# A change to a kernel

A Trainium2 kernel in raw Bass. Each change is traced through the code before it is run; then its result is given, and at the end why.

## The inputs

From the reference program:

~~~python
kernel_name = 'mk_sandwich_d1_jaxref_r4_6f48b5'
~~~

The reference program's inputs, by name, type and shape:

~~~text
L0_attn_x: float32 [4, 1024, 256]
L0_attn_w1: float32 [256, 256]
L0_attn_w2: float32 [256, 256]
L0_attn_w3: float32 [256, 256]
L0_attn_conv_w: float32 [256, 1, 3]
L0_attn_conv_b: float32 [256]
L0_attn_A_w: float32 [512, 256]
L0_attn_A_b: float32 [512]
L0_attn_B_w: float32 [512, 256]
L0_attn_B_b: float32 [512]
L0_attn_C_w: float32 [256, 512]
L0_attn_C_b: float32 [256]
L0_attn_D_w: float32 [256, 256]
L0_attn_D_b: float32 [256]
L0_attn_dl_w: float32 [512, 256]
L0_attn_dl_b: float32 [512]
L0_ffn_ln_gamma: float32 [256]
L0_ffn_ln_beta: float32 [256]
L0_ffn_router_w: float32 [256, 8]
L0_ffn_gate_up_w: float32 [8, 256, 2048]
L0_ffn_down_w: float32 [8, 1024, 256]
L0_ffn_shared_gate_up_w: float32 [256, 512]
L0_ffn_shared_down_w: float32 [256, 256]
~~~

## The kernel

This version passes the check below. Parts that the changes do not touch are left out, as marked.

~~~python
import concourse.bass as bass
from concourse import mybir
from contextlib import ExitStack
F32 = mybir.dt.float32
F32R = mybir.dt.float32r
I32 = mybir.dt.int32
ALU = mybir.AluOpType
ACT = mybir.ActivationFunctionType
AX = mybir.AxisListType
P = 128
B, L, D, H = 4, 1024, 256, 512
E, F, FS, K = 8, 1024, 256, 2
T = B * L
DC, HC, FC, SC = D // P, H // P, F // P, FS // P
HALF = 512
HT = HALF // P
LT = L // P
# ... lines 18 to 27 left out
F_COLS = RT_AT + DC * E
# ... lines 29 to 36 left out
G = 256
# ... lines 38 to 45 left out
ROW = D + 4
ID, CODE, SECOND, MORE = D, D + 1, D + 2, D + 3
SPARE = E * CAP
WB = E * FC // B
# ... lines 50 to 54 left out
def mixer(nc, x, w_e, w_s, weights, full, consts, shared, xs_dram, x1_dram, acc_dram, fill, vec, ident,
          tok_id, pad, zeros, neg_half, tables, group_expert, group_change, group_row, group_code, out):
    with ExitStack() as ctx:
        def sb(name, shape, dt=F32):
            return ctx.enter_context(nc.sbuf_tensor(name, shape, dt))
        def sem(name):
            return ctx.enter_context(nc.semaphore(name))
        w_both = sb("w_both", [P, 2 * W_COLS + HALF // 8], F32R)
        xs_hi = sb("xs_hi", [P, DC, L], F32R)
        xs_lo = sb("xs_lo", [P, DC, L], F32R)
        h_hi = [sb(f"h_hi{i}", [P, HC, HALF], F32R) for i in range(2)]
        h_lo = [sb(f"h_lo{i}", [P, HC, HALF], F32R) for i in range(2)]
        x_in = sb("x_in", [P, LT, D])
        u = sb("u", [P, DC, L + 2])
        cv = sb("cv", [P, DC, L])
        delta = sb("delta", [P, 2, HALF])
        decay = sb("decay", [P, 2, HALF])
        a_cum = sb("a_cum", [P, HALF])
        bx = sb("bx", [P, HALF])
        h = sb("h", [P, 2, HALF])
        carry_a = sb("carry_a", [P, HC])
        carry_h = sb("carry_h", [P, HC])
        s = sb("s", [P, DC, HALF])
        g = sb("g", [P, DC, HALF])
        xr = sb("xr", [P, HT, D])
        xnt = sb("xnt", [P, XS, DC, HALF])
        w_sh = sb("w_sh", [P, S_COLS])
        n2 = sb("n2", [P, 2, HT, ROW])
# ... lines 83 to 107 left out
        run_flat = sb("run_sum", [P, E * LT])
        count = sb("count", [P, E])
        offset = sb("offset", [P, E])
        before = sb("before", [P, P])
        slot_round = sb("slot_round", [P, LT, K])
        slot_now = sb("slot_now", [P, 2, HT, K], I32)
        e_raw = sb("e_raw", [P, WS, CW])
        e_high = sb("e_high", [P, WS, CW])
        w_full = sb("w_full", [P, F_COLS])
        ones = sb("ones", [P, HALF])
        w_hi, w_lo = w_both[:, 0:W_COLS], w_both[:, W_COLS:2 * W_COLS]
        start_row, limits, number = tables
        star = sb("star", [P, 3], I32)
        star_f, star_top, star_code, star_groups = [sb(f"star_{i}", [P, 1]) for i in ("f", "top", "code", "groups")]
        star_mask = sb("star_mask", [P, E])
        end_row = sb("end_row", [P, E], I32)
        n_all, pairs, kept, groups = [sb(name, [P, E]) for name in ("n_all", "pairs", "kept", "groups")]
        singles, single_end, single_start, single_base = [sb(f"single_{name}", [P, E]) for name in ("count", "end", "start", "base")]
        group_end = sb("group_end", [P, E + 1])
        past, passed = [decay[:, 0, i * 256:i * 256 + NP * E].rearrange("p (g e) -> p g e", e=E) for i in range(2)]
        over = decay[:, 1, 0:E * MAXG].rearrange("p (e j) -> p e j", e=E)
        unused, expert_f, passed_f, row_f, starred = [decay[:, 1, (4 + i) * 48:(4 + i) * 48 + NP] for i in range(5)]
        steady, fresh = [decay[:, 1, (9 + i) * 48:(9 + i) * 48 + NS] for i in range(2)]
        single_ring = [nc.alloc_sbuf_tensor_at(f"single_ring{at}", [P, places, 2 * CW], F32R, offset=at)
                       for at, places in ((XNT_AT, 5), (H_AT, 2), (FULL_AT, 1))]
# ... lines 133 to 139 stand in the diff
        x_loaded = [sem(f"x_loaded{i}") for i in range(2)]
        xr_loaded = sem("xr_loaded")
        x1_stored = sem("x1_stored")
        scattered = [sem(f"scattered{i}") for i in range(2)]
        meta_done = sem("meta_done")
# ... lines 145 to 151 stand in the diff
        a_aggr, d_aggr = sem("a_aggr"), sem("d_aggr")
        root_a, root_d = sem("root_a"), sem("root_d")
        mv_ready, rs_ready, xn_ready = sem("mv_ready"), sem("rs_ready"), sem("xn_ready")
        t1_done, xt_ready = sem("t1_done"), sem("xt_ready")
        u_done, u_copied, cv0_ready, cv_ready = sem("u_done"), sem("u_copied"), sem("cv0_ready"), sem("cv_ready")
        silu_ready, xs_hi_ready, xs_lo_ready = sem("silu_ready"), sem("xs_hi_ready"), sem("xs_lo_ready")
        dl_done, a_done, b_done = sem("dl_done"), sem("a_done"), sem("b_done")
        below_ready, exp_ready, ln_ready = sem("below_ready"), sem("exp_ready"), sem("ln_ready")
        delta_ready, da_ready, abar_ready = sem("delta_ready"), sem("da_ready"), sem("abar_ready")
        acum_ready, bx_ready, h_ready = sem("acum_ready"), sem("bx_ready"), sem("h_ready")
        carried_a, carried_h = sem("carried_a"), sem("carried_h")
        h_hi_ready, h_lo_ready = sem("h_hi_ready"), sem("h_lo_ready")
        s_done, s_ready = sem("s_done"), sem("s_ready")
        g_done, g_ready, z_ready = sem("g_done"), sem("g_ready"), sem("z_ready")
        w3_done = sem("w3_done")
        mv2_ready, rs2_ready, yn_ready = sem("mv2_ready"), sem("rs2_ready"), sem("yn_ready")
        x1_ready, mv3_ready, rs4_ready, n2_ready = sem("x1_ready"), sem("mv3_ready"), sem("rs4_ready"), sem("n2_ready")
        t2_done, xnt_ready, logits_done = sem("t2_done"), sem("xnt_ready"), sem("logits_done")
        shifted, probs_exp, counted = sem("shifted"), sem("probs_exp"), sem("counted")
        counts_done, route_steps, slots_ready = sem("counts_done"), sem("route_steps"), sem("slots_ready")
        e_raw_loaded = [sem(f"e_raw_loaded{i}") for i in range(WS)]
        e_stored = [sem(f"e_split_stored{i}") for i in range(WS)]
        e_hi_made, e_lo_made = sem("e_hi_made"), sem("e_lo_made")
        before_set, before_made = sem("before_set"), sem("before_made")
        star_steps, star_ready, plan_ready = sem("star_steps"), sem("star_ready"), sem("plan_ready")
        def free(engine, what):
            if what == "x_ps":
                engine.wait_ge(yn_ready, 2 * B + 1)
            elif what == "gu_ps":
                engine.wait_ge(s_hid, 4 * B)
            elif what == "down_ps":
                engine.wait_ge(s_out, 4 * B)
                engine.wait_ge(slots_ready, B + 2)
            elif what == "xg":
                engine.wait_ge(s_done, 4 * B + 2)
                engine.wait_ge(cv_ready, 4 * B + 2)
            elif what == "gate":
                engine.wait_ge(xs_lo_ready, 4 * B)
                engine.wait_ge(plan_ready, 1)
            elif what == "tables":
                engine.wait_ge(plan_ready, 2)
            elif what == "x1":
# ... lines 194 to 200 stand in the diff
        quad = lambda v: v.rearrange("p (a b c) -> p a b c", a=2, b=2)
        xs_flat = [flat(v[:, :, :]) for v in (xs_hi, xs_lo)]
        d_base = (FC - 2) * GUW + D_AT
        gu_ring = [w_both[:, f * GUW:(f + 1) * GUW] for f in range(FC - 2)] + [v[:, 0:GUW] for v in xs_flat]
        d_ring = [w_both[:, d_base + f * 2 * D:d_base + (f + 1) * 2 * D] for f in range(FC - 2)]
        d_ring += [v[:, GUW + at:GUW + at + 2 * D] for v, at in zip(xs_flat, (0, D_AT))]
        u_flat, cv_flat, x_flat = flat(u[:, :, :]), flat(cv[:, :, :]), flat(x_in[:, :, :])
        x_home = [flat(v[:, :, :])[:, X_AT:X_AT + 2 * DC * G] for v in h_hi]
        h_home = [flat(v[:, :, :])[:, 0:4 * G] for v in h_lo]
        by_tile = lambda v: v.rearrange("p (t d) -> p t d", d=D)
        acc = [by_tile(flat(xnt[:, k, :, :])) for k in range(XS)] + [by_tile(x_flat[:, k * TC * D:(k + 1) * TC * D]) for k in range(2)]
        acc += [by_tile(flat(s[:, :, :]))]
        x1 = [by_tile(flat(v[:, :, :])[:, k * TC * D:(k + 1) * TC * D]) for v in (e_raw, e_high) for k in range(2)]
        homes = (gu_ring, d_ring, [v[:, :, :] for v in single_ring], quad(u_flat[:, R_AT:R_AT + 2 * GT * ROW]), quad(x_home[0]), quad(x_home[1]),
                 u_flat[:, R_AT + 2 * GT * ROW:R_AT + 2 * GT * ROW + DC * G].rearrange("p (c g) -> p c g", g=G),
                 cv_flat[:, 0:4 * G].rearrange("p (i g) -> p i g", g=G),
                 h_home[0].rearrange("p (i g) -> p i g", g=G), h_home[1].rearrange("p (i g) -> p i g", g=G),
                 quad(cv_flat[:, 4 * G:4 * G + 2 * GT * D]), acc, x1, flat(xr[:, :, :]))
        e_sync, e_gpsimd, e_tensor, e_scalar, e_vector = experts(
            nc, ctx, w_s, xs_dram, acc_dram, x1_dram, out, group_expert, group_change, group_row, group_code, vec, ident, neg_half,
            homes, banks, star, free)
        block = ctx.enter_context(nc.Block())
        raw_w = xnt[:, :, :, :].rearrange("p s c l -> p (s c l)")
        y_n = g[:, :, :].rearrange("p c l -> p (c l)").rearrange("p (t d) -> p t d", d=D)
        LINKS = 17 + 2 * K
        UNITS = [(half, j) for half in range(2) for j in range(HC)]
        NU = len(UNITS)
        xt = cv
# ... lines 229 to 251 stand in the diff
                "b2/0 A5/0 dl6/0 b3/0 A6/0 dl7/0 b4/0 d0.0/0 d0.1/0 b5/0 A7/0 d0.2/0 d0.3/0 b6/0 b7/0 d0.4/0 d0.5/0 t0/1 t1/1 "
                "t2/1 t3/1 u0/1 u1/1 u2/1 u3/1 d1.0/0 d1.1/0 d0.7/0 d1.2/0 d0.8/0 d1.3/0 g0/0 g1/0 d1.4/0 dl0/1 d1.5/0 dl1/1 A0/1 "
                "A1/1 y0/0 dl2/1 y1/0 dl3/1 A2/1 b0/1 dl4/1 d1.7/0 b1/1 A3/1 b2/1 d1.8/0 A4/1 dl5/1 A5/1 dl6/1 b3/1 A6/1 b4/1 "
                "dl7/1 d0.0/1 d0.1/1 A7/1 d0.2/1 b5/1 d0.3/1 d1.9/0 b6/1 d0.4/1 b7/1 d0.5/1 t0/2 t1/2 t2/2 t3/2 u0/2 u1/2 u2/2 "
                "u3/2 d1.0/1 d1.11/0 g0/1 d1.1/1 g1/1 d1.2/1 d1.3/1 dl0/2 dl1/2 d1.4/1 d1.5/1 A0/2 y0/1 A1/2 dl2/2 y1/1 dl3/2 "
                "A2/2 b0/2 dl4/2 b1/2 A3/2 dl5/2 d0.7/1 A4/2 b2/2 d0.8/1 dl6/2 A5/2 A6/2 b3/2 dl7/2 d1.7/1 b4/2 A7/2 d0.0/2 "
                "d0.1/2 b5/2 d1.8/1 d0.2/2 d0.3/2 b6/2 d1.9/1 d0.4/2 b7/2 d0.5/2 t0/3 t1/3 t2/3 t3/3 u0/3 u1/3 u2/3 u3/3 d1.0/2 "
                "g0/2 d1.1/2 d1.11/1 g1/2 d1.2/2 d1.3/2 dl0/3 A0/3 dl1/3 y0/2 d1.4/2 d1.5/2 y1/2 A1/3 dl2/3 b0/3 dl3/3 b1/3 A2/3 "
                "dl4/3 d0.7/2 A3/3 dl5/3 A4/3 dl6/3 b2/3 A5/3 d0.8/2 A6/3 b3/3 dl7/3 d1.7/2 d1.8/2 A7/3 b4/3 d1.9/2 b5/3 d0.0/3 "
                "b6/3 d0.1/3 d0.2/3 d0.3/3 d1.11/2 b7/3 d0.4/3 d0.5/3 g0/3 g1/3 g0/4 d1.0/3 d1.1/3 y0/3 d1.2/3 d1.3/3 g1/4 d1.4/3 "
                "d1.5/3 d0.7/3 y1/3 d0.8/3 g0/5 d0.9/3 g1/5 y0/4 g0/6 y1/4 d0.11/3 x0/3 g1/6 d1.7/3 x1/3 d1.8/3 y0/5 d1.9/3 y1/5 "
                "g0/7 d1.11/3 g1/7 y0/6 y1/6 y0/7 y1/7",
            "scalar":
                "p0/0 N0/0 N1/0 t0/0 t1/0 t2/0 p1/0 t3/0 p2/0 u0/0 w0/0 w1/0 u1/0 u2/0 u3/0 c0/0 c1/0 p3/0 w2/0 S0/0 S1/0 r0/0 "
                "r1/0 c2/0 c3/0 w3/0 p4/0 S2/0 be0/0 S3/0 exp0/0 ln0/0 be1/0 exp1/0 ln1/0 r2/0 r3/0 abar0/0 w4/0 be2/0 exp2/0 "
                "be3/0 abar1/0 exp3/0 ln2/0 ln3/0 w5/0 hi0/0 w6/0 be4/0 abar2/0 exp4/0 abar3/0 ln4/0 w7/0 be5/0 exp5/0 be6/0 "
                "abar4/0 hi1/0 exp6/0 ln5/0 hi2/0 ln6/0 hi3/0 w8/0 abar5/0 w9/0 be7/0 exp7/0 ln7/0 abar6/0 d0.0/0 w10/0 d0.1/0 "
                "hi4/0 N0/1 d0.2/0 d0.3/0 w11/0 abar7/0 N1/1 hi5/0 t0/1 t1/1 w12/0 t2/1 t3/1 hi6/0 hi7/0 d0.6/0 u0/1 u1/1 u2/1 "
                "u3/1 w13/0 c0/1 w14/0 c1/1 d1.0/0 d0.16/0 d1.1/0 d0.7/0 c2/1 c3/1 d0.8/0 d1.2/0 S0/1 d1.3/0 S1/1 S2/1 w15/0 S3/1 "
                "r0/1 r1/1 w0/1 s0/0 r2/1 r3/1 w1/1 s1/0 be0/1 exp0/1 ln0/1 be1/1 exp1/1 ln1/1 w2/1 d1.6/0 e0/0 be2/1 exp2/1 e1/0 "
                "w3/1 abar0/1 be3/1 exp3/1 ln2/1 d1.16/0 ln3/1 abar1/1 abar2/1 w4/1 be4/1 exp4/1 ln4/1 d1.7/0 w5/1 abar3/1 hi0/1 "
                "be5/1 hi1/1 exp5/1 be6/1 exp6/1 d1.8/0 ln5/1 ln6/1 abar4/1 w6/1 hi2/1 w7/1 hi3/1 d0.0/1 be7/1 abar5/1 exp7/1 "
                "d0.1/1 abar6/1 ln7/1 w8/1 d0.2/1 d0.3/1 hi4/1 N0/2 w9/1 hi5/1 w10/1 abar7/1 N1/2 hi6/1 w11/1 t0/2 t1/2 t2/2 t3/2 "
                "d1.10/0 d0.6/1 w12/1 hi7/1 u0/2 u1/2 u2/2 u3/2 c0/2 c1/2 c2/2 c3/2 s0/1 w13/1 w14/1 S0/2 d1.0/1 S1/2 d1.1/1 S2/2 "
                "S3/2 s1/1 r0/2 w15/1 r1/2 d1.2/1 d1.3/1 r2/2 be0/2 exp0/2 ln0/2 w0/2 be1/2 r3/2 d0.16/1 exp1/2 ln1/2 w1/2 d1.6/1 "
# ... lines 277 to 286 left out
                "e1/4 w14/3 x0/3 d1.7/3 w15/3 d1.8/3 s0/6 e0/5 x1/3 s1/6 d1.10/3 e1/5 s0/7 s1/7 e0/6 e1/6 e0/7 e1/7",
            "vector":
# ... lines 289 to 306 left out
                "w13/3 d0.12/3 x0/3 w14/3 clip0/6 w15/3 times0/6 clip1/6 d1.10/3 x1/3 times1/6 d1.11/3 clip0/7 d1.12/3 clip1/7 "
# ... lines 308 to 316 left out
        def run(name, stages):
            for word in ORDER[name].split():
                stage, b = word.split("/")
                kind = stage.rstrip("0123456789.")
                stages[kind](int(b), *(int(i) for i in stage[len(kind):].split(".") if i))
        def W(hi_lo, at, c, width, lo=0, n=P):
            return hi_lo[:, at + c * width + lo:at + c * width + lo + n]
        @block.sync
        def _(sp):
            rows_of_star, weights_of_star, third_rows, other_groups = e_sync(sp)
            def load_x(b, half):
                sp.dma_start(x_in[:, half * HT:(half + 1) * HT, :], x[b, rows_of(half), :].rearrange("(t p) d -> p t d", p=P)
                             ).then_inc(x_loaded[half], 16)
            def passed(semaphore, value):
                sp.wait_ge(semaphore, value)
                sp.sem_inc(sp_seen, 1)
            def rows_of(half):
                return slice(half * HALF, (half + 1) * HALF)
            def load_xr(b, half):
                k = b * 2 + half
                passed(x1_stored, k * 16 + 16)
                passed(n2_ready, k + 1)
                sp.dma_start(xr[:, :, :], x[b, rows_of(half), :].rearrange("(t p) d -> p t d", p=P)).then_inc(xr_loaded, 16)
            def store_x1(b, half):
                passed(x1_ready, b * 2 + half + 1)
# ... lines 342 to 350 stand in the diff
                c = b * WB + n
                slot = c % WS
                ahead = c + WS - 1
                if ahead < B * WB:
                    if c > 0:
                        sp.wait_ge(e_stored[ahead % WS], ahead // WS * 32)
                    load_raw(ahead)
                sp.wait_ge(e_lo_made, b * WB + n + 1)
                to = w_s[b * 2 + n // FC, n % FC, :, :]
                sp.dma_start(to[:, 0:CW], e_high[:, slot, :]).then_inc(e_stored[slot], 16)
                sp.dma_start(to[:, CW:2 * CW], e_raw[:, slot, :]).then_inc(e_stored[slot], 16)
            def load_weights(to, at, src, chunks, loaded):
                sp.dma_start(to[:, at:at + chunks * src.shape[1]].rearrange("p (c n) -> p c n", c=chunks),
                             src.rearrange("(c p) n -> p c n", p=P)).then_inc(loaded, 16)
            spare = pad[:, :, :].rearrange("p m d -> p (m d)")
            load_x(0, 0)
            load_x(0, 1)
            for n in range(2):
                load_weights(raw_w, *weights[n], w_raw_loaded[n])
            load_weights(w_full, *full[0], w_full_loaded[0])
            sp.dma_start(vec[:, :], consts).then_inc(vec_loaded, 16)
# ... lines 372 to 378 stand in the diff
            for n in range(WS - 1):
                load_raw(n)
            def spare_rows(b):
                sp.wait_ge(consts_made, 2)
                sp.dma_start(xs_dram[SPARE:SPARE + G, :].rearrange("(p m) d -> p (m d)", p=P), spare).then_inc(ends_cleared, 16)
                sp.wait_ge(start_made, 1)
                sp.dma_start(acc_dram[T:T + G, :].rearrange("(p m) d -> p (m d)", p=P), zeros[:, 0:GT * D]).then_inc(ends_cleared, 16)
            def next_x(b, half):
                passed(t1_done, (b - 1) * 4 + 2 * half + 2)
                load_x(b, half)
            def first_rows(b):
                sp.wait_ge(star_ready, 1)
                sp.wait_ge(cv_ready, 4 * B + 2)
                for half in range(2):
                    sp.wait_ge(scattered[half], (B - 1) * 16 * HT * K)
                rows_of_star(b)
                rows_of_star(b, 1)
            def first_weights(b):
                sp.wait_ge(s_done, 4 * B + 2)
                for i in range(WS):
                    sp.wait_ge(e_stored[i], 32 * ((B * WB - 1 - i) // WS + 1))
                weights_of_star()
            run("sync", {"rw": first_rows, "ww": first_weights, "spare": spare_rows, "x": next_x, "n": lambda b, n: next_chunk(b, n), "xr": load_xr, "st": store_x1,
                         "sh": store_shared})
            sp.wait_ge(ends_ready, 1)
# ... lines 404 to 406 left out
            store_shared(2 * B - 1)
# ... lines 408 to 410 left out
            for half in range(2):
                sp.wait_ge(scattered[half], B * 16 * HT * K)
            other_groups()
        @block.tensor
        def _(pe):
# ... lines 416 to 420 left out
            def full(out, w, x, first, last):
                return nc.tensor.matmul(out, w, x, start=first, stop=last)
            def x_turn(b, n):
# ... lines 424 to 430 left out
                for t in range(HT):
                    i = nc.tensor.transpose(banks[n][:, t * P:(t + 1) * P],
                                            x_in[:, half * HT + t, c * P:(c + 1) * P], ident[:, :])
                i.then_inc(t1_done, 1)
            def u_product(b, n):
                half, o = n // 2, n % 2
                cols = slice(half * HALF, (half + 1) * HALF)
                if b == 0 and n == 0:
                    pe.wait_ge(w_full_loaded[0], 16)
                pe.wait_ge(xt_ready, b * 4 + 2 * half + 2)
                for c in range(DC):
                    i = full(banks[n][:, :], W(w_full, W1_AT, c, D, o * P), xt[:, c, cols], c == 0, c == DC - 1)
                i.then_inc(u_done, 1)
            def unit_product(b, n, at, bank, done):
                half, j = UNITS[n]
                cols = slice(half * HALF, (half + 1) * HALF)
# ... lines 447 to 468 left out
            def b_unit(b, n):
                pe.wait_ge(bx_ready, b * NU + n + 2)
                if n == 0 and b > 0:
                    pe.wait_ge(s_out, 2 * b)
                unit_product(b, n, B_AT, 4, b_done)
            def d_stage(b, half, d):
                k = b * 2 + half
                if d in (0, 1):
                    cols = slice(half * HALF, (half + 1) * HALF)
                    o = d
                    if o == 0:
                        pe.wait_ge(yn_ready, k + 1)
                        if k == 0:
                            pe.wait_ge(w_lo_ready, len(weights))
                        if half == 0:
                            pe.wait_ge(xs_lo_ready, 4 * b + 4)
                    out = banks[6 + o][:, :]
                    for c in range(DC):
                        product(out, W(w_hi, DD_AT, c, D, o * P), W(w_lo, DD_AT, c, D, o * P),
                                xs_hi[:, c, cols], xs_lo[:, c, cols], c == 0, False)
                    if o == 0:
                        pe.wait_ge(h_lo_ready, k * HC + HC + 2)
                    for c in range(HC):
                        i = product(out, W(w_hi, C_AT, c, D, o * P), W(w_lo, C_AT, c, D, o * P),
                                    h_hi[half][:, c, :], h_lo[half][:, c, :], False, c == HC - 1)
                    i.then_inc(s_done, 1)
                if d in (2, 3):
                    o = d - 2
# ... lines 497 to 503 stand in the diff
                if d in (4, 5):
# ... lines 505 to 511 stand in the diff
                        toks = slice(t * P, (t + 1) * P)
                        for c in range(DC):
                            part = banks[6 + t // 2][:, at + c * P:at + (c + 1) * P]
                            nc.tensor.matmul(part, s[:, c, toks], ident[:, :], start=c == 0, stop=False, is_transpose=True)
                        for c in range(DC):
                            i = full(out, g[:, c, toks], W(w_full, W3_AT, c, D, 0, D), False, c == DC - 1)
                        i.then_inc(w3_done, 1)
                if d in (7, 8):
                    c = d - 7
                    if c == 0:
                        pe.wait_ge(n2_ready, k + 2)
                        pe.wait_ge(slots_ready, b + 1 if b < B - 1 else b + half + 1)
                        if half == 1:
                            pe.wait_ge(xnt_ready, 2 * k)
                    else:
                        pe.wait_ge(xnt_ready, 2 * k + 1)
                    for t in range(HT):
                        i = nc.tensor.transpose(banks[5][:, t * P:(t + 1) * P], n2[:, half, t, c * P:(c + 1) * P], ident[:, :])
                    i.then_inc(t2_done, 1)
                if d == 9:
# ... lines 532 to 538 stand in the diff
                        for c in range(DC):
                            i = full(banks[5][:, t * E:(t + 1) * E], xnt[:, kt % XS, c, toks], W(w_full, RT_AT, c, E, 0, E),
                                     c == 0, c == DC - 1)
                    i.then_inc(logits_done, 1)
                if d == 11:
                    r, first, n = round_of(b, half)
                    pe.wait_ge(counted, r + 1)
                    if r == 0:
                        pe.wait_ge(before_made, 1)
                    nc.tensor.matmul(counts[:, 0:E], before[:, :], count[:, :], start=True, stop=True)
                    nc.tensor.matmul(counts[:, E:2 * E], ones[:, 0:P], count[:, :], start=True, stop=True).then_inc(counts_done, 1)
            def sh_gate(k, f):
                if f == 0:
                    pe.wait_ge(w_sh_loaded, 32)
                    pe.wait_ge(u_copied, min(k + 2, B) * 4)
                    pe.wait_ge(bx_ready, min(k + 1, B) * NU + 2)
                if k:
                    pe.wait_ge(s_hid, 2 * k - 1 + f)
                pe.wait_ge(xnt_ready, 2 * k + 2)
                for bank, at, done in ((2 * f, 0, sg_done), (2 * f + 1, FS, su_done)):
                    for c in range(DC):
                        i = full(banks[bank][:, :], W(w_sh, SGU_AT, c, 2 * FS, at + f * P), xnt[:, k % XS, c, :],
                                 c == 0, c == DC - 1)
                    i.then_inc(done, 1)
            def sh_down(k, f):
                pe.wait_ge(s_hid, 2 * k + 2)
                if k or f:
                    pe.wait_ge(s_out, 2 * k + f)
                for t in range(2):
                    toks = slice((2 * f + t) * P, (2 * f + t + 1) * P)
                    for c in range(SC):
                        i = full(banks[4][:, t * D:(t + 1) * D], hid_of(k)[:, c, toks], W(w_sh, SDN_AT, c, D, 0, D),
# ... lines 571 to 576 left out
        def _(act):
# ... lines 578 to 584 left out
            def split_high(b, n):
                at, src, chunks = weights[n]
                cols = slice(at, at + chunks * src.shape[1])
                act.wait_ge(w_raw_loaded[n], 16)
                nc.scalar.activation(w_hi[:, cols], raw_w[:, cols], ACT.Copy).then_inc(w_hi_ready, 1)
            def normalise_x(b, half):
                act.wait_ge(rs_ready, 2 * b + half + 1)
                for t in range(half * HT, (half + 1) * HT):
                    i = nc.scalar.activation(x_in[:, t, :], x_in[:, t, :], ACT.Identity, bias=nm[:, t:t + 1],
                                             scale=rs[:, t:t + 1])
                i.then_inc(xn_ready, 1)
            def copy_xt(b, n):
# ... lines 597 to 600 left out
                nc.scalar.activation(xt[:, c, half * HALF:(half + 1) * HALF], banks[n][:, :], ACT.Copy).then_inc(xt_ready, 1)
            def copy_u(b, n):
# ... lines 603 to 606 left out
                nc.scalar.activation(u[:, o, 1 + half * HALF:1 + (half + 1) * HALF], banks[n][:, :], ACT.Copy).then_inc(u_copied, 1)
            def conv_middle(b, n):
# ... lines 609 to 612 left out
                nc.scalar.activation(cv[:, o, half * HALF:(half + 1) * HALF], u[:, o, 1 + half * HALF:1 + (half + 1) * HALF], ACT.Identity,
                                     bias=vec[:, V_CB + o:V_CB + o + 1],
                                     scale=vec[:, V_CW + 3 * o + 1:V_CW + 3 * o + 2]).then_inc(cv0_ready, 1)
            def silu_cv(b, n):
                cols = (slice(None), n % 2, slice(n // 2 * HALF, (n // 2 + 1) * HALF))
# ... lines 618 to 620 left out
            def round_xs(b, n):
                cols = (slice(None), n % 2, slice(n // 2 * HALF, (n // 2 + 1) * HALF))
# ... lines 623 to 651 left out
            def d_stage(b, half, d):
# ... lines 653 to 674 left out
                if d == 16:
# ... lines 676 to 678 left out
                    for t in range(HT):
                        i = nc.scalar.activation(n2[:, half, t, 0:D], xr[:, t, :], ACT.Identity, bias=nm4[:, t:t + 1],
# ... lines 681 to 683 left out
                    c = d - 7
                    act.wait_ge(t2_done, 2 * k + c + 1)
                    if k == 0:
                        act.wait_ge(w_lo_ready, len(weights))
                    nc.scalar.activation(xnt[:, k % XS, c, :], banks[5][:, :], ACT.Identity,
                                         bias=vec[:, V_BE + c:V_BE + c + 1],
                                         scale=vec[:, V_G + c:V_G + c + 1]).then_inc(xnt_ready, 1)
                if d == 10:
                    r, first, n = round_of(b, half)
                    take_table("exp_ln")
                    act.wait_ge(shifted, r + 1)
                    nc.scalar.activation(prob[:, 0:n, :], prob[:, 0:n, :], ACT.Exp).then_inc(probs_exp, 1)
            def w_stage(b, n):
                c = b * WB + n
                act.wait_ge(e_raw_loaded[c % WS], c // WS * 16 + 16)
                if c >= WS:
                    act.wait_ge(e_stored[c % WS], c // WS * 32)
                nc.scalar.activation(e_high[:, (b * WB + n) % WS, :].bitcast(F32R), e_raw[:, (b * WB + n) % WS, :], ACT.Copy).then_inc(e_hi_made, 1)
            def sh_silu(k, f):
                take_table("silu")
                act.wait_ge(s_clipped, 2 * k + f + 1)
                nc.scalar.activation(hid_of(k)[:, f, :], hid_of(k)[:, f, :], ACT.Silu).then_inc(s_silu, 1)
            def sh_copy(k, f):
                act.wait_ge(sd_done, 2 * k + f + 1)
# ... lines 708 to 713 stand in the diff
            all_groups()
        @block.vector
        def _(dve):
            seeds, first_lo, all_groups = e_vector(dve)
            def moments(source, stats, out, n, order, count, aggregated, all_tiles, var, by, shift, ready):
                for t in range(n):
                    i = nc.vector.bn_stats(stats[:, t, :], source(t))
                i.then_inc(order, 1)
                dve.wait_ge(order, count)
                dve.sem_inc(stats_seen, 1)
                for t in range(n):
                    i = nc.vector.bn_aggr(out[:, t, :], stats[:, t, :])
                i.then_inc(aggregated, 1)
                dve.wait_ge(aggregated, all_tiles)
                nc.vector.tensor_scalar(out[:, :, 0], out[:, :, 0], -1.0, None, ALU.mult)
                nc.vector.tensor_scalar(var, out[:, :, 1], by, shift, ALU.mult, ALU.add).then_inc(ready, 1)
            def split_low(b, n):
                at, src, chunks = weights[n]
                cols = slice(at, at + chunks * src.shape[1])
                dve.wait_ge(w_hi_ready, n + 1)
                nc.vector.tensor_tensor(w_lo[:, cols], raw_w[:, cols], w_hi[:, cols], ALU.subtract).then_inc(w_lo_ready, 1)
            def bias_sum(b):
                dve.wait_ge(vec_loaded, 16)
                nc.vector.memset(linear[:, :], LINEAR)
# ... lines 738 to 740 left out
            def x_moments(b, half):
                tiles = slice(half * HT, (half + 1) * HT)
                dve.wait_ge(x_loaded[half], b * 16 + 16)
                moments(lambda t: x_in[:, half * HT + t, :], st[:, tiles, :], mv[:, tiles, :], HT, x_order, b * 2 + half + 1,
                        a_aggr, b * 2 + half + 1, ve[:, tiles], 1.0, EPS, mv_ready)
            def conv_sides(b, n):
                half, o = n // 2, n % 2
                at = half * HALF
                cols = (slice(None), o, slice(at, at + HALF))
                dve.wait_ge(cv0_ready, b * 4 + n + 1)
                nc.vector.scalar_tensor_tensor(out=cv[cols], in0=u[:, o, at:at + HALF],
# ... lines 752 to 754 left out
                nc.vector.scalar_tensor_tensor(out=cv[cols], in0=u[:, o, at + 2:at + HALF + 2],
                                               scalar=vec[:, V_CW + 3 * o + 2:V_CW + 3 * o + 3],
                                               in1=cv[cols], op0=ALU.mult, op1=ALU.add).then_inc(cv_ready, 1)
            def xs_remainder(b, n):
                cols = (slice(None), n % 2, slice(n // 2 * HALF, (n // 2 + 1) * HALF))
# ... lines 760 to 776 left out
            def acum_unit(b, n):
# ... lines 778 to 781 left out
                if n == 0 and b > 0:
                    dve.wait_ge(s_stored[0][0], 16 * b)
                if n > 0:
                    dve.wait_ge(carried_a, b * HC + min(n, HC))
                nc.vector.tensor_tensor_scan(a_cum[:, :], decay[:, n % 2, :], zeros[:, 0:HALF],
                                             1.0 if first else carry_a[:, j:j + 1], ALU.mult, ALU.add).then_inc(acum_ready, 1)
                if first:
                    dve.wait_ge(acum_ready, b * NU + n + 1)
                    nc.vector.tensor_copy(carry_a[:, j:j + 1], a_cum[:, HALF - 1:HALF]).then_inc(carried_a, 1)
            def bx_unit(b, n):
# ... lines 792 to 796 left out
                if n == 0 and b > 0:
                    dve.wait_ge(s_stored[0][1], 16 * b)
# ... lines 799 to 801 left out
            def h_unit(b, n):
# ... lines 803 to 810 left out
                nc.vector.tensor_tensor_scan(h[:, n % 2, :], ones[:, 0:HALF], bx[:, :],
                                             0.0 if first else carry_h[:, j:j + 1], ALU.mult, ALU.add).then_inc(h_ready, 1)
                if first:
                    dve.wait_ge(h_ready, b * NU + n + 1)
                    nc.vector.tensor_copy(carry_h[:, j:j + 1], h[:, n % 2, HALF - 1:HALF]).then_inc(carried_h, 1)
            def d_stage(b, half, d):
# ... lines 817 to 834 left out
                rows = n2[:, :, :, :].rearrange("p h t c -> p (h t) c")[:, first:first + n, :]
# ... lines 836 to 848 left out
                if d == 11:
                    dve.wait_ge(probs_exp, r + 1)
                    for m in range(K):
                        v, pk = vals[m], picks[m]
                        top_code = (rows[:, :, CODE:CODE + 1].rearrange("p t k -> p (t k)"), bests)[m]
# ... lines 854 to 873 left out
                    nc.vector.tensor_tensor(rows[:, :, SECOND:SECOND + 1].rearrange("p t k -> p (t k)"), vals[1],
                                            totals, ALU.mult)
                    nc.vector.tensor_tensor(rows[:, :, MORE:MORE + 1].rearrange("p t k -> p (t k)"), bests,
                                            totals, ALU.mult)
                    nc.vector.tensor_copy(rows[:, :, ID:ID + 1].rearrange("p t k -> p (t k)").bitcast(I32),
# ... lines 879 to 891 left out
                    nc.vector.tensor_copy(slot_now[:, :, :, :].rearrange("p h t k -> p (h t) k")[:, first:first + n, :],
                                          slot_round[:, 0:n, :]).then_inc(slots_ready, 1)
            nc.vector.memset(neg_half[:, :], -0.5)
            nc.vector.memset(ones[:, :], 1.0)
            nc.vector.memset(zeros[:, :], 0.0).then_inc(start_made, 1)
            for edge in (0, L + 1):
                nc.vector.memset(u[:, :, edge:edge + 1], 0.0)
            for e in range(E):
                nc.vector.memset(desc[:, :, e:e + 1], float(E - e))
                i = nc.vector.memset(fill[:, e:e + 1], float(e * CAP - 1))
            i.then_inc(start_made, 1)
            dve.wait_ge(start_made, 2)
            dve.sem_inc(slots_ready, 1)
            dve.sem_inc(yn_ready, 1)
            dve.sem_inc(route_steps, 1)
            dve.sem_inc(delta_ready, 2)
            dve.sem_inc(da_ready, 2)
            dve.sem_inc(bx_ready, 2)
            dve.sem_inc(cv_ready, 2)
            dve.sem_inc(n2_ready, 1)
            seeds()
            def w_stage(b, n):
                dve.wait_ge(e_hi_made, b * WB + n + 1)
                nc.vector.tensor_tensor(e_raw[:, (b * WB + n) % WS, :], e_raw[:, (b * WB + n) % WS, :], e_high[:, (b * WB + n) % WS, :],
                                        ALU.subtract).then_inc(e_lo_made, 1)
            def sh_clip(k, f):
                dve.wait_ge(sg_done, 2 * k + f + 1)
                if buf_of(k) == 0:
                    dve.wait_ge(h_lo_ready, min(k + 1, B) * NU + 2)
                else:
                    dve.wait_ge(da_ready, B * NU + 2)
                if k >= 1:
                    dve.wait_ge(sd_done, 2 * k if k < B else 2 * k - 2)
                nc.vector.tensor_scalar(hid_of(k)[:, f, :], banks[2 * f][:, :], CLIP, -CLIP,
                                        ALU.min, ALU.max).then_inc(s_clipped, 1)
            def sh_times(k, f):
                dve.wait_ge(s_silu, 2 * k + f + 1)
                dve.wait_ge(su_done, 2 * k + f + 1)
                nc.vector.tensor_tensor(hid_of(k)[:, f, :], banks[2 * f + 1][:, :], hid_of(k)[:, f, :],
                                        ALU.mult).then_inc(s_hid, 1)
            def fullest(b):
                def chosen(i, step):
                    i.then_inc(star_steps, 1)
                    dve.wait_ge(star_steps, step)
                chosen(nc.vector.tensor_tensor(star_mask[:, :], fill[:, :], start_row[:, :], ALU.subtract), 1)
                chosen(nc.vector.tensor_reduce(star_top[:, :], star_mask[:, :], AX.X, ALU.max), 2)
                chosen(nc.vector.tensor_tensor(star_mask[:, :], star_mask[:, :], star_top[:, :].to_broadcast([P, E]), ALU.is_equal), 3)
                chosen(nc.vector.tensor_tensor(star_mask[:, :], star_mask[:, :], desc[:, 0, :], ALU.mult), 4)
                chosen(nc.vector.tensor_reduce(star_code[:, :], star_mask[:, :], AX.X, ALU.max), 5)
                chosen(nc.vector.tensor_tensor(star_mask[:, :], star_mask[:, :], star_code[:, :].to_broadcast([P, E]), ALU.is_equal), 6)
                chosen(nc.vector.tensor_scalar(star_f[:, :], star_code[:, :], -1.0, float(E), ALU.mult, ALU.add), 7)
                nc.vector.tensor_copy(star[:, 0:1], star_f[:, :])
                for par in range(2):
                    i = nc.vector.tensor_scalar(star[:, 1 + par:2 + par], star_f[:, :], float(CAP), float(par * G), ALU.mult, ALU.add)
                i.then_inc(star_ready, 1)
# ... lines 947 to 1040 left out
        def _(pool):
# ... lines 1042 to 1057 left out
            def x_root(b, half):
                tiles = slice(half * HT, (half + 1) * HT)
# ... lines 1060 to 1066 left out
            def d_stage(b, half, d):
# ... lines 1068 to 1074 left out
                if d >= 12:
# ... lines 1076 to 1079 left out
                    for m in range(K):
                        nc.gpsimd.indirect_dma_start(
                            out=xs_dram, out_offset=bass.IndirectOffsetOnAxis(ap=slot_now[:, half, t, m:m + 1], axis=0),
                            in_=n2[:, half, t, :], in_offset=None).then_inc(scattered[half], 16)
# ... lines 1084 to 1097 left out
TC = 4
# ... lines 1099 to 1101 left out
def experts(nc, ctx, w_s, xs_dram, acc_dram, x1_dram, out, group_expert, group_change, group_row, group_code, vec, ident, neg_half,
# ... lines 1103 to 1105 left out
    def sem(name):
        return ctx.enter_context(nc.semaphore(name))
    LAG = 3
    w_gu, w_d, w_single, rows, xg_hi, xg_lo, xg_f, gate, hg_hi, hg_lo, y, acc, x1, small = homes
# ... lines 1110 to 1137 left out
    h_hi_ready, h_lo_ready, y_ready = sem("e_h_hi"), sem("e_h_lo"), sem("e_y_ready")
# ... lines 1139 to 1148 left out
    def sync(sp):
        def next_rows(i, n):
# ... lines 1151 to 1155 left out
            sp.dma_start(rows[:, to, 0:tiles, :], xs_dram[bass.ds(row, rows_of_slot), :].rearrange("(t p) d -> p t d", p=P)
# ... lines 1157 to 1194 left out
        def first_rows(b, par=0):
            row = sp.value_load(star[0:1, 1 + par:2 + par], min_val=0, max_val=SPARE)
            sp.dma_start(rows[:, par, :, :], xs_dram[bass.ds(row, G), :].rearrange("(t p) d -> p t d", p=P)
# ... lines 1198 to 1204 left out
        def others():
            def move_x1(c):
                if c % 2 == 0:
                    sp.dma_start(token_rows(out)[c, :, :, :], token_rows(x1_dram)[c, :, :, :]).then_inc(x1_moved, 16)
                else:
                    sp.dma_start(x1[c // 2], token_rows(x1_dram)[c, :, :, :]).then_inc(x1_moved, 16)
            free(sp, "x1")
# ... lines 1212 to 1221 left out
            for c in range(NC):
                sp.dma_start(acc[c], acc_dram[c * TC * P:(c + 1) * TC * P, :].rearrange("(t p) d -> p t d", p=P)
# ... lines 1224 to 1230 left out
    def gpsimd(pool):
        def add_y(i, n):
# ... lines 1233 to 1237 left out
            for t in range(1 if single(n) else GT):
                nc.gpsimd.indirect_dma_start(
                    out=acc_dram, out_offset=bass.IndirectOffsetOnAxis(ap=ids[:, par, t:t + 1], axis=0),
# ... lines 1241 to 1262 left out
    def tensor(pe):
        def turn_rows(i, n, c):
# ... lines 1265 to 1270 left out
            for t in range(1 if single(n) else GT):
                k = nc.tensor.transpose(x_ps[c][:, t * P:(t + 1) * P], rows[:, par, t, c * P:(c + 1) * P], ident[:, :])
            k.then_inc(x_turned, 1)
        def gate_up(i, n, f):
# ... lines 1275 to 1279 left out
            for m, at in enumerate((0, 2 * P)):
                out = gu_ps[f % 2][:, m * G:(m + 1) * G]
                for c in range(DC):
                    cols = slice(at + c * P, at + (c + 1) * P)
# ... lines 1284 to 1302 left out
        def turn_single(i, n, j):
            pe.wait_ge(h_ready, before(i, n, steps_at) + j + 1 + 2)
            pe.wait_ge(h_lo_ready, before(i, n, steps_at) + j)
            for half in range(2):
                part = slice(half * P, (half + 1) * P)
                k = nc.tensor.transpose(turned_ps[j % 2][:, part], gate[:, j, part], ident[:, :])
            k.then_inc(h_turned, 1)
        def down(i, n, f):
# ... lines 1311 to 1314 left out
            if single(n):
                out = down_ps[par][0][:, 0:D]
                for half in range(2):
                    at, toks = 2 * f + half, slice(half * P, (half + 1) * P)
# ... lines 1319 to 1321 left out
            else:
                for t in range(GT):
                    toks = slice(t * P, (t + 1) * P)
# ... lines 1325 to 1403 left out
    def vector(dve):
# ... lines 1405 to 1415 left out
        def weigh(i, n):
            par = n % 2
            meta = lambda at: rows[:, par, :, at:at + 1].rearrange("p t k -> p (t k)")
# ... lines 1419 to 1464 left out
        def rest(plan_singles):
# ... lines 1466 to 1483 left out
            def add_x1(c):
# ... lines 1485 to 1487 left out
                nc.vector.tensor_tensor(acc[c], acc[c], x1[c // 2], ALU.add).then_inc(sum_ready, 1)
# ... lines 1489 to 1518 left out
def program(nc, d, out):
    scratch = lambda name, shape: nc.dram_tensor(name, shape, F32, kind="Internal").ap()
    x1_dram = scratch("x1_scratch", (B, L, D))
    xs_dram = scratch("xs_scratch", (SPARE + G, ROW))
    acc_dram = scratch("acc_scratch", (T + G, D))
    w_s = scratch("w_split", (E, FC, P, 2 * CW))
    with ExitStack() as ctx:
# ... lines 1526 to 1540 left out
        mixer(nc, d["x"], d["w_e"], w_s,
# ... lines 1542 to 1544 left out
              d["vecs"], [(SGU_AT, d["sgu"], DC), (SDN_AT, d["sdn"], SC)], xs_dram, x1_dram, acc_dram,
              fill, vec, ident, tok_id, pad, zeros, neg_half, tables,
              group_expert, group_change, group_row, group_code, out)
def kernel(**inputs):
# ... lines 1549 to 1564 left out
    out = nc.dram_tensor("out", (B, L, D), F32, kind="ExternalOutput").ap()
    program(nc, d, out)
    return run(nc, [arrays], core_ids=[0]).results[0]["out"]
~~~

## The check

Each version is built for the chip and then run in the instruction-level simulator with its race detector on. The run must end, and the outputs must be finite and agree with the reference within bounds. A version can fail by a data race, a semaphore race, a deadlock, NaN or inf, wrong values, a read of memory that it has not written, or a refusal by the build. The simulator fills memory that was never written with NaN and refuses most reads of bytes that still belong to an earlier tile.

## Change 1, to the kernel above

~~~diff
--- before.py
+++ after.py
@@ -133,7 +133,7 @@
         banks = [ctx.enter_context(nc.psum_tensor(f"bank{i}", [P, HALF], F32)) for i in range(8)]
         w_raw_loaded = [sem(f"w_raw_loaded{i}") for i in range(len(weights))]
         vec_loaded = sem("vec_loaded")
-        w_full_loaded = [sem(f"w_full_loaded{i}") for i in range(len(full))]
+        w_full_loaded = [sem("w1_loaded"), sem("w2_w3_router_loaded")]
         w_hi_ready, w_lo_ready = sem("w_hi_ready"), sem("w_lo_ready")
         pad_set, consts_made = sem("pad_set"), sem("consts_made")
         steps, ends_ready, ends_cleared = sem("plan_steps"), sem("ends_ready"), sem("ends_cleared")
@@ -145,7 +145,7 @@
         w_sh_loaded = sem("w_sh_loaded")
         sg_done, su_done, sd_done = sem("sh_gate_done"), sem("sh_up_done"), sem("sh_down_done")
         s_clipped, s_silu, s_hid, s_out = sem("sh_clipped"), sem("sh_silu"), sem("sh_hid"), sem("sh_out")
-        s_stored = [[sem(f"sh_stored{i}{f}") for f in range(2)] for i in range(2)]
+        s_stored = [[sem(f"sh_stored{i}{f}") for f in range(2)] for i in range(3)]
         stats_seen = sp_seen = pool_seen = sem("mixer_waits_seen")
         cdb_made = sem("cdb_made")
         x_order, a_order, d_order, start_made = sem("x_order"), sem("a_order"), sem("d_order"), sem("start_made")
@@ -194,7 +194,7 @@
                 engine.wait_ge(x1_stored, 16 + 32 * B)
             elif what == "acc":
                 engine.wait_ge(ends_cleared, 16 * (E + 2))
-                for i in range(2):
+                for i in range(3):
                     for f in range(2):
                         engine.wait_ge(s_stored[i][f], 16 * sum(buf_of(k) == i for k in range(2 * B)))
         flat = lambda v: v.rearrange("p a b -> p (a b)")
@@ -229,23 +229,25 @@
         counts = banks[5][:, LT * E:(LT + 2) * E]
         hid = [t[:, :, :] for t in (h, delta)]
         sh = [[a_cum[:, :].rearrange("p (t d) -> p t d", d=D), bx[:, :].rearrange("p (t d) -> p t d", d=D)],
-              [x_in[:, 0:2, :], x_in[:, 2:4, :]]]
+              [x_in[:, 0:2, :], x_in[:, 2:4, :]], [x_in[:, 4:6, :], x_in[:, 6:8, :]]]
         def round_of(b, half):
             return (b, 0, LT) if b < B - 1 else (b + half, half * HT, HT)
         def hid_of(k):
             return hid[0 if k < B - 1 else k % 2]
         def buf_of(k):
-            return 0 if k < B - 1 else k % 2
+            return 0 if k < B - 1 else (k - 2) % 3
         def sh_of(k):
             return sh[buf_of(k)]
+        def shared_rows(k, f):
+            return acc_dram[k * HALF + f * 2 * P:k * HALF + (f + 1) * 2 * P, :].rearrange("(t p) d -> p t d", p=P)
         def used(k):
             return 16 * sum(buf_of(i) == buf_of(k) for i in range(k))
         ORDER = {
             "sync":
                 "x0/1 x1/1 n0/0 n1/0 xr0/0 n2/0 n3/0 n4/0 n5/0 n6/0 n7/0 n8/0 n9/0 n10/0 spare/0 n11/0 n12/0 n13/0 n14/0 n15/0 "
-                "st0/0 n0/1 xr1/0 n1/1 sh/0 n2/1 x0/2 n3/1 n4/1 x1/2 n5/1 n6/1 st1/0 n7/1 n8/1 n9/1 n10/1 xr0/1 n11/1 n12/1 n13/1 "
-                "x0/3 x1/3 n14/1 st0/1 n15/1 xr1/1 n0/2 sh/1 n1/2 n2/2 n3/2 n4/2 st1/1 n5/2 n6/2 xr0/2 n7/2 n8/2 n9/2 n10/2 n11/2 "
-                "n12/2 n13/2 sh/2 st0/2 n14/2 xr1/2 n15/2 n0/3 n1/3 n2/3 n3/3 st1/2 n4/3 n5/3 xr0/3 n6/3 n7/3 n8/3 n9/3 st0/3 "
+                "st0/0 n0/1 xr1/0 n1/1 n2/1 x0/2 n3/1 n4/1 x1/2 n5/1 n6/1 st1/0 n7/1 n8/1 n9/1 n10/1 xr0/1 n11/1 n12/1 n13/1 "
+                "x0/3 x1/3 n14/1 st0/1 n15/1 xr1/1 n0/2 n1/2 n2/2 n3/2 n4/2 st1/1 n5/2 n6/2 xr0/2 n7/2 n8/2 n9/2 n10/2 n11/2 "
+                "n12/2 n13/2 st0/2 n14/2 xr1/2 n15/2 n0/3 n1/3 n2/3 n3/3 st1/2 n4/3 n5/3 xr0/3 n6/3 n7/3 n8/3 n9/3 st0/3 "
                 "n10/3 xr1/3 n11/3 rw/3 st1/3 n12/3 sh/3 n13/3 n14/3 n15/3 sh/4 sh/5 ww/3 sh/6",
             "tensor":
                 "t0/0 t1/0 t2/0 t3/0 u0/0 u1/0 u2/0 u3/0 dl0/0 dl1/0 A0/0 A1/0 dl2/0 dl3/0 b0/0 A2/0 b1/0 A3/0 A4/0 dl4/0 dl5/0 "
@@ -342,9 +344,8 @@
                 sp.dma_start(x1_dram[b, rows_of(half), :].rearrange("(t p) d -> p t d", p=P), xr[:, :, :]).then_inc(x1_stored, 16)
             def store_shared(k):
                 for f in range(2):
-                    rows = slice(k * HALF + f * 2 * P, k * HALF + (f + 1) * 2 * P)
                     sp.wait_ge(s_out, 2 * k + f + 1)
-                    sp.dma_start(acc_dram[rows, :].rearrange("(t p) d -> p t d", p=P), sh_of(k)[f]).then_inc(s_stored[buf_of(k)][f], 16)
+                    sp.dma_start(shared_rows(k, f), sh_of(k)[f]).then_inc(s_stored[buf_of(k)][f], 16)
             def load_raw(c):
                 sp.dma_start(e_raw[:, c % WS, :], w_e[c // FC, c % FC, :, :]).then_inc(e_raw_loaded[c % WS], 16)
             def next_chunk(b, n):
@@ -372,7 +373,7 @@
             for n in range(2, len(weights)):
                 load_weights(raw_w, *weights[n], w_raw_loaded[n])
             for n in range(1, len(full)):
-                load_weights(w_full, *full[n], w_full_loaded[n])
+                load_weights(w_full, *full[n], w_full_loaded[1])
             for at, src, chunks in shared:
                 sp.dma_start(w_sh[:, at:at + chunks * src.shape[1]].rearrange("p (c n) -> p c n", c=chunks),
                              src.rearrange("(c p) n -> p c n", p=P)).then_inc(w_sh_loaded, 16)
@@ -497,7 +498,7 @@
                     if o == 0:
                         pe.wait_ge(s_ready, 2 * k + 2)
                         if k == 0:
-                            pe.wait_ge(w_full_loaded[1], 16)
+                            pe.wait_ge(w_full_loaded[1], 48)
                     for c in range(DC):
                         i = full(banks[6 + o][:, :], W(w_full, W2_AT, c, D, o * P), s[:, c, :], c == 0, c == DC - 1)
                     i.then_inc(g_done, 1)
@@ -505,7 +506,7 @@
                     if d == 4:
                         pe.wait_ge(z_ready, k + 1)
                         if k == 0:
-                            pe.wait_ge(w_full_loaded[2], 16)
+                            pe.wait_ge(w_full_loaded[1], 48)
                     for t in ((0, 1), (2, 3))[d - 4]:
                         at = (t % 2) * D
                         out = banks[6 + t // 2][:, at:at + D]
@@ -532,7 +533,7 @@
                     r, first, n = round_of(b, half)
                     pe.wait_ge(xnt_ready, 2 * k + 2)
                     if r == 0:
-                        pe.wait_ge(w_full_loaded[3], 16)
+                        pe.wait_ge(w_full_loaded[1], 48)
                     for t in range(n):
                         kt = b * 2 + (first + t) // HT
                         toks = slice((first + t) % HT * P, ((first + t) % HT + 1) * P)
@@ -708,6 +709,9 @@
                 if used(k):
                     act.wait_ge(s_stored[buf_of(k)][f], used(k))
                 nc.scalar.activation(sh_of(k)[f], banks[4][:, :].rearrange("p (t d) -> p t d", d=D), ACT.Copy).then_inc(s_out, 1)
+                if k < B - 1:
+                    act.wait_ge(s_out, 2 * k + f + 1)
+                    nc.scalar.dma_start(shared_rows(k, f), sh_of(k)[f]).then_inc(s_stored[buf_of(k)][f], 16)
             run("scalar", {"p": split_high, "N": normalise_x, "t": copy_xt, "u": copy_u, "c": conv_middle, "S": silu_cv, "r": round_xs,
                            "be": below_unit, "exp": exp_unit, "ln": ln_unit, "abar": decay_unit, "hi": round_h, "d": d_stage, "w": w_stage,
                            "s": sh_silu, "e": sh_copy, "x": first_hi})
~~~

### Trace

**Step 1. Hunks in order.**
- `w_full_loaded`: four semaphores become two, the second shared by three loads.
- `s_stored`: 2x2 semaphores become 3x2.
- `free("acc")`: the loop covers three buffers.
- `sh` gains `x_in[:, 4:6, :]`, `x_in[:, 6:8, :]`. `buf_of` becomes `(k - 2) % 3` for k >= 3. `shared_rows` is new. Sync order loses `sh/0`, `sh/1`, `sh/2`.
- `store_shared` uses `shared_rows`.
- Loads 1..3 of `full` increment `w_full_loaded[1]`.
- Three tensor waits become 48.
- `sh_copy` issues the store on the scalar queue for k < 3.

**Step 2. Weight loads.** Loads n=1, 2, 3 each add 16, giving 48. Stages d=2, d=4 and d=9 wait for 48. Could 48 pass with one load partly landed? No: 48 is the sum of every increment, so each must be full. The Trainium skill's DMA page warns against intermediate values on a shared semaphore, and no wait here uses one. `w_full_loaded[0]` keeps its single load and its wait of 16. All the loads are issued before the sync order starts, so the larger wait cannot form a cycle. The semaphore total is 4-2 and 4+2, unchanged.

**Step 3. Buffer sequence.** With B=4, `buf_of` gives k=0,1,2 -> 0; k=3 -> 1; k=4 -> 2; k=5 -> 0; k=6 -> 1; k=7 -> 2. `used`: k=0 0, k=1 16, k=2 32, k=3 0, k=4 0, k=5 48, k=6 16, k=7 16. Totals are buffer 0: 64, buffer 1: 32, buffer 2: 32. `free("acc")` computes the same sums with `range(3)`.

**Step 4. Scalar stores.** For k=0, f=0 the activation increments `s_out` to 1, `act.wait_ge(s_out, 1)` follows, then `nc.scalar.dma_start(shared_rows(0, 0), ...)`. The wait is on the producer's completion, so the DMA does not read early. For k=2, f=1 the wait is 6, also exact. The scalar queue is HWDGE and SBUF to DRAM without a cast is legal. The rows are k*512 + f*256 to +256, as before; both sides are [P, 2, D].

**Step 5. Two queues incrementing one semaphore.** `s_stored[0][f]` gets k=0..2 from scalar and k=5 from sync. Can k=5's increment satisfy a wait meant for an earlier one? The k=5 copy first waits for `used(5)` = 48, and its sync store waits for `s_out` 11 or 12. The vector's `acum_unit` waits are 16, 32 and 48, all covered by the scalar stores. At b=1 the wait is 16, and the scalar order has `e0/0`, `e1/0` before `abar0/1`. The first scan then needs a store that is already issued ahead of its own input, so no cycle appears.

**Step 6. Removed sync words.** `sh/0..2` leave sync, while k=3..6 remain and `store_shared(2 * B - 1)` covers k=7. No store is doubled or dropped. k=6 needs k=3's store and k=7 needs k=4's; both stand earlier in sync.

**Step 7. New destination, `x_in` tiles 4:8.** k=4 writes them by scalar. Earlier users are the b=3 load, moments, normalise, and transposes `t2/3`, `t3/3`. The normalise is on scalar after `rs_ready`. `copy_xt` at `t3/3` reads the bank that the transposes filled, so scalar has seen them complete by its data dependence (its wait line is left out). No load of `x_in` follows `x1/3`. The later user is `acc[XS + 1]`, the same bytes, loaded by the expert part. `free("acc")` waits for buffer 2's stores at 32, though its call site is left out. The k=3 and k=6 copies use tiles 0:4 under the same argument.

**Step 8. Buffer 0 at k=5.** This writes `a_cum` and `bx`, last used by b=3 units. `sh_clip(5)` has `buf_of(5) == 0`, thus waits for `h_lo_ready` 34, which follows every h unit and hence every read of `bx`. The copy comes after `s_hid` and `sd_done` of k=5, so it is ordered.

**Step 9. `sh_clip` with a changed `buf_of`.** `hid_of` still alternates on k%2: k=4 uses h, k=5 delta, k=6 h, k=7 delta. The guard still tests `buf_of(k) == 0`. Before, that index matched the hid index; now k=4 has buffer 2 and waits for `da_ready` 34, although it writes h. Is `h_lo_ready` 34 reached otherwise? For f=1, tensor has `d1.0/3` between `g0/4` and `g1/4`, and `d1.0/3` waits for `h_lo_ready` 7*4+4+2 = 34. `sg_done` 10 carries that to `clip1/4`.

**Step 10. `clip0/4` on `h[:, 0, :]`.** `g0/4` waits for `s_hid` 7, `xnt_ready` 10 and `bx_ready` 34. Tensor's last earlier h wait is `d0.0/3` at 30. Neither proves that unit 6 of b=3 was read by the h_lo maker. The vector seeds `da_ready`, `bx_ready` and others but not `h_lo_ready`, which suggests another engine makes h_lo, probably pool. A cover could come from the vector itself: it seeds `yn_ready`, and the half-0 normalisation for k=6 would need pool's root. Its input, `w3_done` of `d0.5/3`, comes before `g0/3` in tensor. If pool takes its root after unit 6's remainder, and vector's y_n stage stands before `clip0/4`, the order holds. The vector words and pool order that decide this are left out.

**Step 11. Other k.** k=5 writes delta after `clip0/3` already waited for `da_ready` 34 on the same in-order vector queue. k=6 writes h after `clip0/5` waited for `h_lo_ready` 34. k=7 waits for `da_ready`. k=0..2 keep their old guard, as does k=3. Only `clip0/4` lost its direct wait.

**Step 12. Weighing.** Weight counts, stores, buffer totals and shapes agree. The riskiest new access is the vector write of `h[:, 0, :]` in `clip0/4`, now without `h_lo_ready`. Its likely cover is the k=6 normalisation chain, since `d0.5/3` feeds it ahead of `g0/3`, `g1/3` and `g0/4`; no printed line proves this. The forecast leans to a pass, with a data race on h as the main alternative.

Verdict before the run: it passes the check (chance of passing: 60 in 100).

### Result

The version failed with a data race.

~~~text
RaceCondition: Single-core race (core 0)
WRITE(h) without proper synchronization with prior op READ(h) which is Pool instruction #173, but this WRITE is only synchronized with Pool instructions through #172.
Prior Instruction I-12294 :  PL TensorTensor wait:S[h_hi_ready]>=31 out=[dt.float32r@h_lo1_set+1024:[[2048, 128], [1, 512]]] in=[dt.float32@h_set:[[1024, 128], [1, 512]], dt.float32r@h_hi1_set+1024:[[2048, 128], [1, 512]]] op=AluOpType.subtract  update:S[h_lo_ready]++1
Current Instruction I-10651 : DVE TensorScalarPtr wait:S[sh_down_done]>=6 out=[dt.float32@h_set:[[1024, 128], [1, 512]]] in=[dt.float32@bank0_set:[[512, 128], [1, 512]], 10, -10] op0=AluOpType.min reverse0=False op1=AluOpType.max reverse1=False apply_transpose=False is_tensor_scalar_addr=False is_scalar_tensor_tensor=False is_tensor_tensor_scan=False negate_second_output=False  update:S[sh_clipped]++1
~~~

## Trying a fix

Steps 9 and 10 found this: DVE I-10651 is `clip0/4` writing `h[:, 0, :]`; Pool I-12294, `h_hi_ready` >= 31, is unit 6 of b=3 reading it. The guard must follow `hid_of`'s choice of tile instead of `buf_of`; k=5 and k=6 carry the same mismatch.

~~~diff
--- before.py
+++ after.py
@@ -921,5 +921,5 @@
             def sh_clip(k, f):
                 dve.wait_ge(sg_done, 2 * k + f + 1)
-                if buf_of(k) == 0:
+                if k < B - 1 or k % 2 == 0:
                     dve.wait_ge(h_lo_ready, min(k + 1, B) * NU + 2)
                 else:
~~~

For k=4 the clip again waits for `h_lo_ready` 34, past Pool's read in unit 6. For k=5 it waits for `da_ready`, while the earlier k=4 wait on the same queue still covers the reuse of `a_cum` and `bx`. The guard is the one the passing kernel evaluated, so a cycle is unlikely. The remaining risk is a second race behind this one, on the new `x_in` tiles or the scalar stores. Chance of passing: 87 in 100.

The patched version passed the check.

The run confirms that testing the hid parity in `sh_clip` removes the reported race; the patched version was not run on a chip. The patch cures the fault: k=4 and k=6 wait for `h_lo_ready`, k=5 for `da_ready`, as in the passing kernel. The three buffers and scalar stores stay. The parity now stands in both `hid_of` and the guard, so a later change must mend both. The k=5 and k=6 waits were not tested alone.

## Why change 1 failed

The rule is a write after read across two engines, taken from the message: the clip must wait for the last reader of the tile that it writes. In the passing kernel `buf_of` and `hid_of` used the same index, so the test on `buf_of` chose the right wait. The Trainium skill's page "Trainium Architecture — The Big Picture" says that engines run in parallel and synchronize only through semaphores, so a chip could overwrite `h` before Pool reads it and spoil `h_lo`. The failing version was not run on a chip.

The trace in hindsight. Step 9 found the changed guard, and step 10 reached the right access and unit 6. The error is in how steps 10 and 12 closed it. Step 10 supposed "If pool takes its root after unit 6's remainder", and step 12 called this the "likely cover" and forecast a pass. The printed tensor order gave only its first link, no printed line gave the rest, and the message refutes the chain: the write is ordered only through Pool #172.

The lost wait was a direct guard, and the tensor words put `g0/4` ahead of `d1.0/3`. A lost direct wait with no printed substitute should have led to a race forecast.

The counts in steps 2, 3 and 9 hold. Step 11's last sentence, "Only `clip0/4` lost its direct wait", is false as worded. `clip1/4` and both clips of k=6 write `h` and waited for `da_ready` in the failing version, and both clips of k=5 write `delta` and waited for `h_lo_ready`. They stayed ordered through the `sg_done` of `g1/4` or through earlier waits on the vector queue, so `clip0/4` was the one left without cover. In the patched version step 8's wait at k=5 is gone; the `h_lo_ready` wait of k=4, earlier on the vector queue, takes its place.

To carry over. When a change renumbers a buffer-choosing function, check every guard that tests it against the buffer actually written there. If a direct wait is lost and no printed wait replaces it, do not assume a cover through another engine's order.
